# A change to a kernel

A Trainium2 kernel in raw Bass. Each change is traced through the code before it is run; then its result is given, and at the end why.

## The inputs

From the reference program:

~~~python
kernel_name = 'mk_perceiver_d2_seqx_r4_64f019'
~~~

The reference program's inputs, by name, type and shape:

~~~text
x: float32 [16, 64, 256]
ctx_1024: float32 [16, 256, 256]
mask_BxS2_ik0: int32 [16, 256]
L0_xattn_ln_l_w: float32 [256]
L0_xattn_ln_l_b: float32 [256]
L0_xattn_ln_c_w: float32 [256]
L0_xattn_ln_c_b: float32 [256]
L0_xattn_Wq: float32 [256, 1024]
L0_xattn_Wkv: float32 [256, 2048]
L0_xattn_Wo: float32 [1024, 256]
L0_xattn_bo: float32 [256]
L0_attn_wq: float32 [256, 64]
L0_attn_bq: float32 [64]
L0_attn_wqc: float32 [64, 128]
L0_attn_bqc: float32 [128]
L0_attn_wqr: float32 [256, 128]
L0_attn_bqr: float32 [128]
L0_attn_wkv: float32 [256, 64]
L0_attn_bkv: float32 [64]
L0_attn_wkr: float32 [256, 128]
L0_attn_bkr: float32 [128]
L0_attn_wkc: float32 [64, 128]
L0_attn_bkc: float32 [128]
L0_attn_wv: float32 [64, 256]
L0_attn_bv: float32 [256]
L0_attn_wo: float32 [256, 256]
L0_attn_bo: float32 [256]
L0_ffn_ln1_g: float32 [256]
L0_ffn_ln1_b: float32 [256]
L0_ffn_ln2_g: float32 [256]
L0_ffn_ln2_b: float32 [256]
L0_ffn_Wq: float32 [256, 256]
L0_ffn_Wk: float32 [256, 256]
L0_ffn_Wv: float32 [256, 256]
L0_ffn_Wo: float32 [256, 256]
L0_ffn_Wg: float32 [256, 8]
L0_ffn_W1: float32 [8, 256, 1024]
L0_ffn_b1: float32 [8, 1024]
L0_ffn_W2: float32 [8, 1024, 256]
L0_ffn_b2: float32 [8, 256]
L1_xattn_Wq: float32 [256, 256]
L1_xattn_bq: float32 [256]
L1_xattn_Wk: float32 [256, 256]
L1_xattn_bk: float32 [256]
L1_xattn_Wv: float32 [256, 256]
L1_xattn_bv: float32 [256]
L1_xattn_Wo: float32 [256, 256]
L1_xattn_bo: float32 [256]
L1_attn_W_Q: float32 [256, 256]
L1_attn_W_K: float32 [256, 256]
L1_attn_W_V: float32 [256, 256]
L1_attn_W_O: float32 [256, 256]
L1_ffn_k0: bool [512, 1024]
L1_ffn_k1: bool [1024, 1024]
L1_ffn_k2: bool [1024, 256]
L1_ffn_s0: float32 []
L1_ffn_s1: float32 []
L1_ffn_s2: float32 []
~~~

## The kernel

This version passes the check below. Parts that the changes do not touch are left out, as marked.

~~~python
from contextlib import ExitStack
import numpy as np
import concourse.bass as bass
from concourse import mybir
F32 = mybir.dt.float32
F32R = mybir.dt.float32r
BF16 = mybir.dt.bfloat16
U8 = mybir.dt.uint8
U32 = mybir.dt.uint32
I32 = mybir.dt.int32
ALU = mybir.AluOpType
ACT = mybir.ActivationFunctionType
AX_X = mybir.AxisListType.X
P = 128
B, N, D, S = 16, 64, 256, 256
T = B * N // P
KD = D // P
H = 16
INNER = 1024
VW = 66
XVW = 18
E, F = 8, 1024
FT = F // P
# ... lines 24 to 36 left out
def build(nc, a, out):
    with ExitStack() as ctx:
        at = [(nc.sbuf_base + 31) // 32 * 32]
        def sb(name, shape, dt=F32):
            size = int(np.prod(shape[1:])) * (1 if dt == U8 else 2 if dt == BF16 else 4)
            here = at[0]
            at[0] += (size + 31) // 32 * 32
            assert at[0] <= nc.sbuf_usable_end, (name, at[0])
            return nc.alloc_sbuf_tensor_at(name, shape, dt, offset=here)
        def sem(name):
            return ctx.enter_context(nc.semaphore(name))
        ps = ctx.enter_context(nc.psum_tensor("ps", [P, 8, 512], F32))
# ... lines 49 to 117 left out
        before = sb("before", [P, P], BF16)
# ... lines 119 to 124 left out
        class X0:
            cin = sb("x0cin", [P, 2, 4, D])
            cn = sb("x0cn", [P, 4, D])
            lat = sb("x0lat", [P, D])
# ... lines 129 to 136 left out
            pT = sb("x0pT", [P, 8, 512])
# ... lines 138 to 140 left out
            attT = sb("x0attT", [P, 8, P])
# ... lines 142 to 149 left out
        h1_at = at[0]
        class SB:
            hT = sb("sa_hT", [P, KD, P])
# ... lines 153 to 158 left out
            neg = sb("sa_neg", [P, 4, 32], BF16)
            negT = sb("sa_negT", [P, P], BF16)
            pT = sb("sa_pT", [P, 4, D])
            rinv = sb("sa_rinv", [P, H])
            att = sb("sa_att", [P, D])
            attT = sb("sa_attT", [P, KD, P])
# ... lines 165 to 196 left out
        maskrow = nc.alloc_sbuf_tensor_at("maskrow", [P, B // 2, S], I32, offset=u_at)
        at[0] = mark1
        ffw0 = sb("ffw0", [P, KD, F], F32R)
        ffw1 = sb("ffw1", [P, FT, F], F32R)
        ffw2 = sb("ffw2", [P, FT, D], F32R)
# ... lines 202 to 208 stand in the diff
            w_lo = sb("x1w_lo", [P, KD, 2, D], F32R)
            latT = sb("x1latT", [P, KD, P])
            qbd = [sb(f"x1qbd{i}", [P, KD, 2, 2, N]) for i in range(2)]
            kT = [sb(f"x1kT{i}", [P, KD, 512]) for i in range(2)]
            v = [sb(f"x1v{i}", [P, 4, H, XVW]) for i in range(2)]
            max = sb("x1max", [P, 2, 4, 2])
            neg = [sb(f"x1neg{i}", [P, 4, 32], BF16) for i in range(2)]
            negT = [sb(f"x1negT{i}", [P, P], BF16) for i in range(2)]
# ... lines 217 to 222 stand in the diff
        fh = [sb(f"fh{i}", [P, 512]) for i in range(2)]
        raw_at = at[0]
        f0 = [sb(f"f0_{i}", [P, FT, 512], F32R) for i in range(2)]
        f1 = [sb("f1_0", [P, FT, 512], F32R), nc.alloc_sbuf_tensor_at("f1_1", [P, FT, 512], F32R, offset=h1_at)]
        raw0, raw1, raw2 = (nc.alloc_sbuf_tensor_at(f"ffraw{i}", [P, k, n], U8, offset=raw_at + o)
                            for i, (k, n, o) in enumerate(((2 * KD, F, 0), (FT, F, 2 * KD * F), (FT, D, (2 * KD + FT) * F))))
# ... lines 229 to 276 left out
        SPANS = ((0, 2 * T), (2 * T, 3 * T))
# ... lines 278 to 292 left out
        for _n in range(-2, 2 * T + 2):
# ... lines 294 to 327 left out
        class Ring:
            def __init__(self, banks, fills, by_dve, fill, by_act_sem, by_dve_sem, more_by_dve=()):
# ... lines 330 to 336 left out
            def bank(self, t, k):
                return self.banks[self.at[t, k] % len(self.banks)]
            def wait_emptied(self, eng, t, k):
                eng.wait_ge(*self.emptied[self.at[t, k]])
            def wait_filled(self, eng, t, k):
                eng.wait_ge(self.fill, self.at[t, k] + 1)
            def wait_free(self, pe, t, k):
                n = self.at[t, k] - len(self.banks)
                if n >= 0:
                    pe.wait_ge(*self.emptied[n])
        class SA:
            fill = sem("sa_fill")
            by_act = sem("sa_by_act")
            by_dve = sem("sa_by_dve")
# ... lines 351 to 359 left out
            neg = sem("sa_neg")
# ... lines 361 to 364 left out
            x_done = sem("sa_x_done")
        class C0:
            fill, by_act, by_dve = SA.fill, SA.by_act, SA.by_dve
# ... lines 368 to 373 left out
            scores = sem("c0_scores")
            exp = sem("c0_exp")
            clip = sem("c0_clip")
            pv = sem("c0_pv")
# ... lines 378 to 380 left out
            x_done = sem("c0_x_done")
        FILLS = [(("x0", 0), k) for k in ("cT0", "cT1", "lat", "q0", "q1") + tuple(f"K{i}" for i in range(4)) + tuple(f"A{g}{par}" for g in range(4) for par in range(2))]
        for t in range(T):
            nxt = t + 1 < T
            FILLS += [(("x0", t), f"v{i}") for i in range(t > 0, 4)]
            FILLS += [(("x0", t + 1), k) for k in ("cT0", "cT1", "lat") if nxt]
            FILLS += [(("x0", t), f"v{i}") for i in range(4, 8)]
            if nxt:
                FILLS += [(("x0", t + 1), k) for k in ("q0", "q1")] + [(("x0", t), "T0")]
                FILLS += [(("x0", t + 1), f"A{g}{par}") for g in range(3) for par in range(2)] + [(("x0", t + 1), "v0"), (("x0", t), "T1")]
# ... lines 391 to 399 stand in the diff
                    return [(m, k)] if routed(_lo, m) else []
                FILLS += _at(_n, "neg")
                FILLS += _at(_n + 2, *(("lat", "rope", "qkc") if is_mla(_n + 2) else ("k", "q"))) + _at(_n - 1, "pv")
# ... lines 403 to 408 stand in the diff
        def bank_of(t, k):
            return RS.bank(("x0", t), k)
        def wait_emptied(eng, t, k):
            RS.wait_emptied(eng, ("x0", t), k)
        def wait_filled(eng, t, k):
            RS.wait_filled(eng, ("x0", t), k)
        def wait_bank(pe, t, k):
            RS.wait_free(pe, ("x0", t), k)
        S_BANK, PV_BANK = (4, 5), 6
        def pe_x0(pe):
            g = X0
            def fill_cT(t, i):
                if i == 0:
                    pe.wait_ge(ln_done, 2 * t + 2)
                wait_bank(pe, t, f"cT{i}")
                dst = bank_of(t, f"cT{i}")
                for tok in range(4):
                    last = nc.tensor.transpose(dst[:, tok * P:tok * P + P], g.cn[:, tok, i * P:i * P + P], ident)
                last.then_inc(C0.fill, 1)
            def fill_lat(t):
                wait_bank(pe, t, "lat")
                dst = bank_of(t, "lat")
                for i in range(KD):
                    last = nc.tensor.transpose(dst[:, i * P:i * P + P], g.lat[:, i * P:i * P + P], ident)
                last.then_inc(C0.fill, 1)
            def fill_q(t, i):
                if i == 0:
                    if t == 0:
                        pe.wait_ge(ld["x0q"], 16)
                    wait_emptied(pe, t, "lat")
# ... lines 439 to 445 left out
                last.then_inc(C0.fill, 1)
            def fill_K(i):
# ... lines 448 to 455 left out
                last.then_inc(C0.fill, 1)
            def fill_A(t, gr):
# ... lines 458 to 467 left out
                for j in range(4):
                    for par in range(2):
# ... lines 470 to 472 left out
                        if j == 3:
                            last.then_inc(C0.fill, 1)
            def fill_v(t, i):
# ... lines 476 to 482 left out
                hi, lo = g.cT_hi[t % 2], g.cT_lo[t % 2]
# ... lines 484 to 488 left out
            def scores(t, u):
# ... lines 490 to 495 left out
                hi, lo = g.cT_hi[t % 2], g.cT_lo[t % 2]
# ... lines 497 to 519 left out
            def fill_T(t, pg):
                pe.wait_ge(C0.att, 2 * t + pg + 1)
                wait_bank(pe, t, f"T{pg}")
                dst = bank_of(t, f"T{pg}")
                for j in range(4):
                    last = nc.tensor.transpose(dst[:, j * P:j * P + P], g.att[:, 4 * pg + j, :], ident)
                last.then_inc(C0.fill, 1)
            def fill_y(t):
# ... lines 528 to 544 left out
            for t in range(T):
                nxt = t + 1 < T
# ... lines 547 to 572 left out
        def act_x0(act):
# ... lines 574 to 577 left out
            def lat(t):
                wait_filled(act, t, "lat")
                for i in range(KD):
                    last = nc.scalar.activation(g.latT[:, i, :], bank_of(t, "lat")[:, i * P:i * P + P], ACT.Identity,
                                                bias=vec("ln_l_b", i), scale=vec("ln_l_w", i))
                last.then_inc(C0.by_act, 1)
            def q(t):
                wait_filled(act, t, "q0")
                nc.scalar.activation(g.qT[:, 0:4, :], bank_of(t, "q0"), ACT.Copy).then_inc(C0.by_act, 1)
# ... lines 587 to 595 left out
            def v(t, i):
                wait_filled(act, t, f"v{i}")
                nc.scalar.activation(g.v[:, i // 2, 0:8, 0:64], bank_of(t, f"v{i}").rearrange("p (h d) -> p h d", h=8), ACT.Copy).then_inc(C0.by_act, 1)
# ... lines 599 to 601 left out
            def attT(t):
                wait_filled(act, t, "T0")
                nc.scalar.activation(g.attT[:, 0:4, :], bank_of(t, "T0"), ACT.Copy).then_inc(C0.by_act, 1)
# ... lines 605 to 614 left out
            for t in range(T):
                nxt = t + 1 < T
# ... lines 617 to 650 left out
        def dve_x0(dve):
            g = X0
            def norm(t, part):
# ... lines 654 to 671 left out
                nc.vector.tensor_scalar(g.cT[:, 1, :], bank_of(t, "cT1"), vec("ln_c_w", 1), vec("ln_c_b", 1), ALU.mult, ALU.add).then_inc(C0.by_dve, 1)
# ... lines 673 to 677 left out
            def q(t):
                wait_filled(dve, t, "q1")
                nc.vector.tensor_copy(g.qT[:, 4:8, :], bank_of(t, "q1")).then_inc(C0.by_dve, 1)
# ... lines 681 to 690 left out
            def v(t, i):
                wait_filled(dve, t, f"v{i}")
                nc.vector.tensor_copy(g.v[:, i // 2, 8:16, 0:64], bank_of(t, f"v{i}").rearrange("p (h d) -> p h d", h=8)).then_inc(C0.by_dve, 1)
            def attend(t, pg):
                n = 2 * t + pg
                dve.wait_ge(C0.pv, n + 1)
                pv = ps[:, PV_BANK:PV_BANK + 2, 0:4 * VW].rearrange("p a (j d) -> p a j d", j=4)
                nc.vector.reciprocal(g.rinv[:, :, :], pv[:, :, :, 64]).then_inc(C0.rinv, 1)
                dve.wait_ge(C0.rinv, n + 1)
                nc.vector.tensor_tensor(g.att[:, 4 * pg:4 * pg + 4, :].rearrange("p j (a d) -> p a j d", a=2), pv[:, :, :, 0:64],
                                        g.rinv[:, :, :].rearrange("p a (j o) -> p a j o", o=1).broadcast_to((P, 2, 4, 64)), ALU.mult).then_inc(C0.att, 1)
            def attT(t):
                wait_filled(dve, t, "T1")
                nc.vector.tensor_copy(g.attT[:, 4:8, :], bank_of(t, "T1")).then_inc(C0.by_dve, 1)
            def residual(t):
# ... lines 706 to 709 left out
                nc.vector.tensor_tensor(xt, xt, rows[:, 0, :], ALU.add).then_inc(C0.x_done, 1)
                dve.wait_ge(C0.x_done, t + 1)
# ... lines 712 to 728 left out
            for t in range(T):
                nxt, more = t + 1 < T, t + 2 < T
# ... lines 731 to 757 left out
        def pool_x0(pool):
            g = X0
            low, high = float(np.exp(np.float32(-11.0))), float(np.exp(np.float32(11.0)))
            def clip(t, u):
                pool.wait_ge(C0.exp, 8 * t + u + 1)
                nc.gpsimd.tensor_scalar(g.pT[:, u, :], g.pT[:, u, :], high, low, ALU.min, ALU.max).then_inc(C0.clip, 1)
# ... lines 764 to 770 left out
            for t in range(T):
                for u in range(8):
                    clip(t, u)
                    if u == 3 and t + 2 < T:
                        ln_rstd_pool(pool, 5, 2 * t + 4)
                    if u == 5 and t + 2 < T:
# ... lines 777 to 785 stand in the diff
            cT_hi = sem("c1_cT_hi")
            s_ps = sem("c1_s_ps")
            max = sem("c1_max")
            neg_hi = sem("c1_neg_hi")
            neg = sem("c1_neg")
            e_ps = sem("c1_e_ps")
            exp = sem("c1_exp")
# ... lines 793 to 807 stand in the diff
            def fill_cT(t, i):
                if i == 0:
                    pe.wait_ge(ld_ctx[1][t % 2], 16 * (t // 2) + 16)
                R1.wait_free(pe, t, f"cT{i}")
                for tok in range(4):
                    last = nc.tensor.transpose(R1.bank(t, f"cT{i}")[:, tok * P:tok * P + P], g.cin[:, t % 2, tok, i * P:i * P + P], ident)
                last.then_inc(C1.fill, 1)
            def fill_lat(t):
                pe.wait_ge(rn_done, ROW_BASE["x1"] + t + 1)
                R1.wait_free(pe, t, "lat")
                for i in range(KD):
                    last = nc.tensor.transpose(R1.bank(t, "lat")[:, i * P:i * P + P], h[:, i * P:i * P + P], ident)
                last.then_inc(C1.fill, 1)
            def fill_q(t):
                R1.wait_emptied(pe, t, "lat")
# ... lines 823 to 827 left out
                last.then_inc(C1.fill, 1)
            def fill_k(t, i):
                if i == 0:
                    if t == 0:
                        pe.wait_ge(C1.w_lo, 1)
                    R1.wait_emptied(pe, t, "cT0")
                    R1.wait_emptied(pe, t, "cT1")
# ... lines 835 to 839 left out
                last.then_inc(C1.fill, 1)
            def fill_v(t, i):
# ... lines 842 to 848 left out
                last.then_inc(C1.fill, 1)
# ... lines 850 to 856 left out
            def scores(t, b):
                quad_free(t, b, False)
                if b == 0:
                    R1.wait_emptied(pe, t, "q")
                    R1.wait_emptied(pe, t, "k0")
                    R1.wait_emptied(pe, t, "k1")
# ... lines 863 to 873 left out
            def fill_neg(t, b):
                pe.wait_ge(C1.neg, 2 * t + b + 1)
                R1.wait_free(pe, t, f"neg{b}")
                nc.tensor.transpose(R1.bank(t, f"neg{b}")[:, 0:N].bitcast(BF16), g.neg[b][:, :, :].rearrange("p r c -> p (r c)"), identb[:, :]).then_inc(C1.fill, 1)
            def exponents(t, b):
                R1.wait_emptied(pe, t, f"neg{b}")
# ... lines 880 to 892 left out
            def fill_pv(t):
# ... lines 894 to 896 left out
                R1.wait_emptied(pe, t, "v0")
                R1.wait_emptied(pe, t, "v1")
                R1.wait_free(pe, t, "pv")
# ... lines 900 to 903 left out
                            last = nc.tensor.matmul(R1.bank(t, "pv")[64 * b:64 * b + 64, hd * XVW:hd * XVW + XVW],
                                                    g.pT[:, b, kt, r, hf, par * N:par * N + N], g.v[t % 2][:, 2 * b + kt, hd, :],
                                                    start=(kt == 0), stop=(kt == 1), skip_group_check=True)
                last.then_inc(C1.fill, 1)
            def fill_T(t):
                R1.wait_emptied(pe, t, "pv")
                R1.wait_free(pe, t, "T")
                for i in range(KD):
                    last = nc.tensor.transpose(R1.bank(t, "T")[:, i * P:i * P + P], g.att[:, i * P:i * P + P], ident)
                last.then_inc(C1.fill, 1)
            def fill_y(t):
                R1.wait_emptied(pe, t, "T")
                R1.wait_free(pe, t, "y")
                for k in range(KD):
                    last = nc.tensor.matmul(R1.bank(t, "y")[:, 0:D], g.attT[:, k, :], xw[:, k, 3, :], start=(k == 0), stop=(k == KD - 1))
                last.then_inc(C1.fill, 1)
            pe.wait_ge(ld["xw"], 64)
            fill_cT(0, 0)
            fill_cT(0, 1)
            fill_k(0, 0)
            fill_k(0, 1)
            fill_v(0, 0)
# ... lines 926 to 960 stand in the diff
                R1.wait_filled(act, t, f"cT{i}")
                if t > 0:
                    R1.wait_filled(act, t - 1, "v1")
                nc.scalar.activation(g.cT_hi[:, i, :], R1.bank(t, f"cT{i}"), ACT.Copy).then_inc(C1.cT_hi, 1)
            def lat(t):
                R1.wait_filled(act, t, "lat")
                nc.scalar.activation(g.latT[:, :, :], R1.bank(t, "lat")[:, 0:D], ACT.Copy).then_inc(C1.by_act, 1)
            def k(t):
                R1.wait_filled(act, t, "k0")
                nc.scalar.activation(g.kT[t % 2][:, 0, :], R1.bank(t, "k0"), ACT.Identity, bias=vec("xbk", 0)).then_inc(C1.by_act, 1)
            def v(t):
                R1.wait_filled(act, t, "v0")
                nc.scalar.activation(g.v[t % 2][:, 0:2, :, 0:16], R1.bank(t, "v0").rearrange("p (k h d) -> p k h d", k=2, d=16), ACT.Copy).then_inc(C1.by_act, 1)
            def neg(t, b):
                R1.wait_filled(act, t, f"neg{b}")
                nc.scalar.activation(g.negT[b][:, :], R1.bank(t, f"neg{b}")[:, 0:N].bitcast(BF16), ACT.Copy).then_inc(C1.by_act, 1)
            def exps(t, b):
                act.wait_ge(C1.e_ps, 2 * t + b + 1)
                if t > 0:
                    R1.wait_filled(act, t - 1, "pv")
# ... lines 981 to 983 left out
            def attT(t):
                R1.wait_filled(act, t, "T")
                for i in range(KD):
                    last = nc.scalar.activation(g.attT[:, i, :], R1.bank(t, "T")[:, i * P:i * P + P], ACT.Identity, bias=vec("xbv", i))
                last.then_inc(C1.by_act, 1)
            act.wait_ge(ld["xw"], 64)
            nc.scalar.activation(g.w_hi[:, :, :, :], xw[:, :, 1:3, :], ACT.Copy).then_inc(C1.w_hi, 1)
            cT_upper(0, 0)
            cT_upper(0, 1)
# ... lines 993 to 1015 stand in the diff
                dve.wait_ge(C1.cT_hi, 2 * t + i + 1)
                nc.vector.tensor_tensor(g.cT_lo[:, i, :], R1.bank(t, f"cT{i}"), g.cT_hi[:, i, :].bitcast(F32), ALU.subtract).then_inc(C1.by_dve, 1)
            def norm(t):
                if t > 0:
                    R1.wait_filled(dve, t - 1, "lat")
                row_apply(dve, t, x[:, t, :], [h[:, :]], "x1")
            def q(t):
# ... lines 1023 to 1029 left out
                last.then_inc(C1.by_dve, 1)
            def k(t):
                R1.wait_filled(dve, t, "k1")
                nc.vector.tensor_scalar(g.kT[t % 2][:, 1, :], R1.bank(t, "k1"), vec("xbk", 1), None, ALU.add).then_inc(C1.by_dve, 1)
            def v(t):
                R1.wait_filled(dve, t, "v1")
                nc.vector.tensor_copy(g.v[t % 2][:, 2:4, :, 0:16], R1.bank(t, "v1").rearrange("p (k h d) -> p k h d", k=2, d=16)).then_inc(C1.by_dve, 1)
            def maximum(t, b):
# ... lines 1038 to 1041 left out
                if t > 0:
                    R1.wait_filled(dve, t - 1, f"neg{b}")
                nc.vector.tensor_scalar(g.neg[b][:, :, 0:2], g.max[:, b, :, :], -1.0, None, ALU.mult).then_inc(C1.neg_hi, 1)
                dve.wait_ge(C1.neg_hi, n + 1)
                nc.vector.scalar_tensor_tensor(g.neg[b][:, :, 2:4], g.max[:, b, :, :], -1.0, g.neg[b][:, :, 0:2], ALU.mult, ALU.subtract).then_inc(C1.neg, 1)
            def attend(t):
                R1.wait_filled(dve, t, "pv")
                if t > 0:
                    R1.wait_filled(dve, t - 1, "T")
                pv = R1.bank(t, "pv")[:, 0:H * XVW].rearrange("p (h d) -> p h d", h=H)
                nc.vector.reciprocal(g.rinv[:, :], pv[:, :, 16]).then_inc(C1.rinv, 1)
                dve.wait_ge(C1.rinv, t + 1)
                nc.vector.tensor_tensor(g.att[:, :].rearrange("p (h d) -> p h d", h=H), pv[:, :, 0:16],
                                        g.rinv[:, :].rearrange("p (h o) -> p h o", o=1).broadcast_to((P, H, 16)), ALU.mult).then_inc(C1.by_dve, 1)
            def residual(t):
                xt = x[:, t, :]
                R1.wait_filled(dve, t, "y")
                nc.vector.tensor_tensor(xt, R1.bank(t, "y")[:, 0:D], xt, ALU.add).then_inc(C1.by_dve, 1)
                R1.wait_emptied(dve, t, "y")
                nc.vector.tensor_tensor(xt, xt, rows[:, 2, :], ALU.add).then_inc(C1.x_done, 1)
                dve.wait_ge(C1.x_done, t + 1)
# ... lines 1063 to 1074 left out
            cT_lower(0, 0)
            cT_lower(0, 1)
            k(0)
            v(0)
            combine(0)
            combine(1)
# ... lines 1081 to 1107 stand in the diff
            for phase, t in X1_ROWS:
                row_rstd(pool, t, X1_ROWS[phase, t] % 2, phase, X1_ROWS[phase, t])
# ... lines 1110 to 1116 stand in the diff
                return w_sq[0 if ITEMS[n][0] == "ffn" else 1]
            def fill_hT(n):
                pe.wait_ge(rn_done, ROW_APPLIED[n])
                RS.wait_free(pe, n, "hT")
                for k in range(KD):
                    last = nc.tensor.transpose(RS.bank(n, "hT")[:, k * P:k * P + P], h[:, k * P:k * P + P], ident)
                last.then_inc(SA.fill, 1)
            def fill_lat(n):
                RS.wait_emptied(pe, n, "hT")
                RS.wait_free(pe, n, "lat")
                for k in range(KD):
                    last = nc.tensor.matmul(RS.bank(n, "lat")[:, 0:P], w_mla[:, k, 0:P], g.hT[:, k, :], start=(k == 0), stop=(k == 1))
                last.then_inc(SA.fill, 1)
            def fill_rope(n):
# ... lines 1131 to 1135 left out
                last.then_inc(SA.fill, 1)
            def fill_qkc(n):
                RS.wait_emptied(pe, n, "lat")
# ... lines 1139 to 1141 left out
                last.then_inc(SA.fill, 1)
            def fill_qk(n, what):
                if what == "k":
                    RS.wait_emptied(pe, n, "hT")
# ... lines 1146 to 1150 left out
                last.then_inc(SA.fill, 1)
            def fill_v(n):
# ... lines 1153 to 1158 left out
                last.then_inc(SA.fill, 1)
            def scores(n):
# ... lines 1161 to 1187 left out
            def fill_neg(n):
                pe.wait_ge(SA.neg, n + 1)
                RS.wait_free(pe, n, "neg")
                nc.tensor.transpose(RS.bank(n, "neg")[:, 0:N].bitcast(BF16), g.neg[:, :, :].rearrange("p r c -> p (r c)"), identb[:, :]).then_inc(SA.fill, 1)
            def exponents(n):
# ... lines 1193 to 1212 left out
            def fill_pv(n, hf):
                if hf == 0:
                    pe.wait_ge(SA.exp, n + 1)
                    RS.wait_emptied(pe, n, "v")
                    RS.wait_free(pe, n, "pv")
# ... lines 1218 to 1222 left out
                        last = nc.tensor.matmul(RS.bank(n, "pv")[rows_b, hd * XVW:hd * XVW + XVW], g.pT[rows_b, r, at_p:at_p + N], g.v[n % 3][rows_b, hd, :],
                                                start=True, stop=True, skip_group_check=True)
                if hf == 1:
                    last.then_inc(SA.fill, 1)
            def fill_T(n):
                RS.wait_emptied(pe, n, "pv")
                RS.wait_free(pe, n, "T")
                for k in range(KD):
                    last = nc.tensor.transpose(RS.bank(n, "T")[:, k * P:k * P + P], g.att[:, k * P:k * P + P], ident)
                last.then_inc(SA.fill, 1)
            def fill_y(n):
                RS.wait_emptied(pe, n, "T")
                RS.wait_free(pe, n, "y")
                for k in range(KD):
                    w = w_mlao[:, k, :] if ITEMS[n][0] == "mla" else square(n)[:, k, 3, :]
                    last = nc.tensor.matmul(RS.bank(n, "y")[:, 0:D], g.attT[:, k, :], w, start=(k == 0), stop=(k == 1))
                last.then_inc(SA.fill, 1)
            def fill_mT(n):
# ... lines 1241 to 1244 left out
                last.then_inc(SA.fill, 1)
            def fill_router(n):
# ... lines 1247 to 1250 left out
                last.then_inc(SA.fill, 1)
            def fill_rank(n):
# ... lines 1253 to 1259 left out
                nc.tensor.matmul(dst[:, E:2 * E], ones[:, :], picked_to[:, t, :], start=True, stop=True, skip_group_check=True).then_inc(SA.fill, 1)
            pe.wait_ge(SA.ready, span + 1)
            if span == 0:
                pe.wait_ge(ld["wg"], 16)
                pe.wait_ge(pool_setup, 7)
# ... lines 1265 to 1271 stand in the diff
                fill_rope(lo)
                x0_values(T - 1, 1)
                fill_qkc(lo)
                fill_v(lo)
                x0_T(T - 1, 1)
                fill_hT(lo + 1)
# ... lines 1278 to 1285 stand in the diff
                if is_mla(n + 2):
                    fill_lat(n + 2)
                    if ahead:
                        scores(n + 1)
                    fill_rope(n + 2)
                    if back:
                        fill_pv(n - 1, 0)
# ... lines 1293 to 1312 left out
                if here:
                    exponents(n)
                if back:
                    fill_y(n - 1)
                if n + 3 < hi:
                    fill_hT(n + 3)
                if routed(span, n - 2):
# ... lines 1320 to 1326 stand in the diff
                RS.wait_filled(act, n, "hT")
                bank = RS.bank(n, "hT")
                if ITEMS[n][0] == "ffn":
                    for k in range(KD):
                        last = nc.scalar.activation(g.hT[:, k, :], bank[:, k * P:k * P + P], ACT.Identity, bias=vec("ln1_b", k), scale=vec("ln1_g", k))
                else:
                    last = nc.scalar.activation(g.hT[:, :, :], bank[:, 0:D].rearrange("p (k n) -> p k n", k=KD), ACT.Copy)
                last.then_inc(SA.by_act, 1)
            def lat(n):
                RS.wait_filled(act, n, "lat")
                nc.scalar.activation(g.cqkvT[:, :], RS.bank(n, "lat")[:, 0:P], ACT.Gelu, bias=vec("bqkv")).then_inc(SA.by_act, 1)
            def qkc(n):
# ... lines 1339 to 1343 left out
                nc.scalar.activation(g.kT[n % 3][:, 0, :], bank[:, P:2 * P], ACT.Gelu, bias=vec("bkc")).then_inc(SA.by_act, 1)
# ... lines 1345 to 1349 left out
            def q(n):
                RS.wait_filled(act, n, "q")
                for par in range(2):
                    last = nc.scalar.activation(g.qbd[n % 3][:, :, :, par, :], RS.bank(n, "q")[:, 0:D].rearrange("p (k b n) -> p k b n", k=2, b=2), ACT.Copy,
                                                scale=par_of[:, par:par + 1])
                last.then_inc(SA.by_act, 1)
            def v(n):
                RS.wait_filled(act, n, "v")
                nc.scalar.activation(g.v[n % 3][:, :, 0:16], RS.bank(n, "v")[:, 0:D].rearrange("p (h d) -> p h d", h=H), ACT.Copy).then_inc(SA.by_act, 1)
            def neg(n):
                RS.wait_filled(act, n, "neg")
                nc.scalar.activation(g.negT[:, :], RS.bank(n, "neg")[:, 0:N].bitcast(BF16), ACT.Copy).then_inc(SA.by_act, 1)
            def exps(n):
                act.wait_ge(SA.e_ps, n + 1)
                nc.scalar.activation(g.pT[:, :, :], QS[:, :, 0:D], ACT.Exp, scale=0.25).then_inc(SA.exp, 1)
            def attT(n):
# ... lines 1366 to 1370 left out
                else:
                    last = nc.scalar.activation(g.attT[:, :, :], bank[:, 0:D].rearrange("p (k n) -> p k n", k=KD), ACT.Copy)
                last.then_inc(SA.by_act, 1)
            def mT(n):
                RS.wait_filled(act, n, "mT")
                for k in range(KD):
                    last = nc.scalar.activation(g.mT[:, k, :], RS.bank(n, "mT")[:, k * P:k * P + P], ACT.Identity, bias=vec("ln2_b", k), scale=vec("ln2_g", k))
                last.then_inc(SA.by_act, 1)
# ... lines 1379 to 1393 stand in the diff
                if is_mla(n + 2):
                    lat(n + 2)
# ... lines 1396 to 1401 left out
                if back:
                    attT(n - 1)
                if here:
                    exps(n)
                if n + 3 < hi:
                    hT(n + 3)
                if routed(span, n - 2):
# ... lines 1409 to 1417 stand in the diff
                stage, t = ITEMS[n]
                if n > lo:
                    RS.wait_filled(dve, n - 1, "hT")
                row_apply(dve, t, x[:, t, :], [u[:, t, :], h[:, :]] if stage == "ffn" else [h[:, :]], stage)
            def rotate(n):
# ... lines 1423 to 1426 left out
                last.then_inc(SA.by_dve, 1)
# ... lines 1428 to 1430 left out
            def v(n):
                RS.wait_filled(dve, n, "v")
                nc.vector.tensor_copy(g.v[n % 3][:, :, 0:16], RS.bank(n, "v")[:, 0:D].rearrange("p (h d) -> p h d", h=H)).then_inc(SA.by_dve, 1)
            def k(n):
                RS.wait_filled(dve, n, "k")
                nc.vector.tensor_copy(g.kT[n % 3][:, :, :], RS.bank(n, "k")[:, 0:D].rearrange("p (k n) -> p k n", k=KD)).then_inc(SA.by_dve, 1)
            def maximum(n):
# ... lines 1438 to 1440 left out
                if n > lo:
                    RS.wait_filled(dve, n - 1, "neg")
                nc.vector.tensor_scalar(g.neg[:, :, 0:4], g.max[:, :, :], -1.0, None, ALU.mult).then_inc(SA.neg_hi, 1)
                dve.wait_ge(SA.neg_hi, n + 1)
                nc.vector.scalar_tensor_tensor(g.neg[:, :, 4:8], g.max[:, :, :], -1.0, g.neg[:, :, 0:4], ALU.mult, ALU.subtract).then_inc(SA.neg, 1)
            def attend(n):
                RS.wait_filled(dve, n, "pv")
                if n > lo:
                    RS.wait_filled(dve, n - 1, "T")
                pv = RS.bank(n, "pv")[:, 0:H * XVW].rearrange("p (h d) -> p h d", h=H)
                nc.vector.reciprocal(g.rinv[:, :], pv[:, :, 16]).then_inc(SA.rinv, 1)
                dve.wait_ge(SA.rinv, n + 1)
                nc.vector.tensor_tensor(g.att[:, :].rearrange("p (h d) -> p h d", h=H), pv[:, :, 0:16],
                                        g.rinv[:, :].rearrange("p (h o) -> p h o", o=1).broadcast_to((P, H, 16)), ALU.mult).then_inc(SA.by_dve, 1)
            def residual(n):
# ... lines 1456 to 1460 left out
                nc.vector.tensor_tensor(dst, RS.bank(n, "y")[:, 0:D], dst, ALU.add).then_inc(SA.by_dve, 1)
                RS.wait_emptied(dve, n, "y")
                idx = ROWS[NEXT[stage], t]
                row_statistics(dve, dst, idx % 2, idx)
            def moe_norm(n):
# ... lines 1466 to 1487 stand in the diff
                if is_mla(n + 2):
                    rotate(n + 2)
                elif front:
                    k(n + 2)
                if back:
                    attend(n - 1)
                if routed(span, n - 4) or routed(span, n - 3):
# ... lines 1495 to 1509 left out
        def pool_self(pool, span):
            lo, hi = SPANS[span]
# ... lines 1512 to 1515 left out
            def add_u(n):
# ... lines 1517 to 1519 left out
                nc.gpsimd.tensor_tensor(x[:, t, :], x[:, t, :], u[:, t, :], ALU.add).then_inc(SA.x_done, 1)
# ... lines 1521 to 1546 left out
        class MO:
# ... lines 1548 to 1569 left out
            hi = sem("mo_hi")
# ... lines 1571 to 1667 left out
        def expert_part(b, i):
            s = b % 2
            hi, lo, w, sl = ((ew1_hi, ew1_lo, ew1, slice(i, i + 1)), (ew2_hi, ew2_lo, ew2, slice(4 * i - 8, 4 * i - 4)))[i // 2]
            return hi[s][:, sl, :], lo[s][:, sl, :], w[s][:, sl, :]
        def expert_upper(act, b, i):
            hi, lo, w = expert_part(b, i)
# ... lines 1674 to 1677 left out
        def expert_lower(dve, b, i):
            hi, lo, w = expert_part(b, i)
            dve.wait_ge(MO.w_hi, 4 * b + i + 1)
            nc.vector.tensor_tensor(lo, w, hi.bitcast(F32), ALU.subtract).then_inc(MO.w_lo_dve, 1)
        def expert_lower_pool(pool, b, i):
            hi, lo, w = expert_part(b, i)
# ... lines 1684 to 1911 left out
        class FF:
# ... lines 1913 to 1921 left out
            hi = sem("ff_hi")
# ... lines 1923 to 1929 left out
        def act_ff_weights(act, t):
            act.wait_ge(ld_ff, 48)
            one = bass.ds(t, 1)
            nc.scalar.activation(ffw1[:, one, :], raw1[:, one, :], ACT.Identity, bias=minus1[:, :], scale=2.0).then_inc(FF.w, 1)
            nc.scalar.activation(ffw2[:, one, :], raw2[:, one, :], ACT.Identity, bias=minus1[:, :], scale=2.0).then_inc(FF.w, 1)
# ... lines 1935 to 1992 left out
        def dve_ff(dve):
# ... lines 1994 to 1997 left out
            def norm(t):
                if t > 1:
                    dve.wait_ge(FF.xT_ps, t - 1)
                row_apply(dve, t, x[:, t, :], [fn[t % 2][:, :]], "mlp")
# ... lines 2002 to 2038 left out
        def _(sp):
# ... lines 2040 to 2132 left out
            for t in range(2, T):
                R1.wait_filled(sp, t - 2, "cT1")
                ctx_tile(1, t, t % 2)
            sp.wait_ge(C1.x_done, T)
# ... lines 2137 to 2147 left out
        def _(pool):
# ... lines 2149 to 2155 left out
            pool.wait_ge(C0.x_done, T)
# ... lines 2157 to 2162 left out
        @block.scalar
        def _(act):
            act.wait_ge(ld["const"], 32)
# ... lines 2166 to 2173 stand in the diff
            dve.wait_ge(ld["const"], 32)
            dve.wait_ge(ld["x"], 16)
            nc.vector.tensor_copy(identb[:, :], ident).then_inc(setup, 1)
# ... lines 2177 to 2179 left out
            nc.vector.tensor_copy(one_row[:, :], row_is[:, 0:1].broadcast_to((P, P)))
            for i in range(2):
                nc.vector.tensor_tensor(pick_row[:, i, :], row_is[:, i:i + 1].broadcast_to((P, P)), row_is[:, 2 + i:3 + i].broadcast_to((P, P)), ALU.add)
# ... lines 2183 to 2190 stand in the diff
            pe.wait_ge(ld["const"], 32)
# ... lines 2192 to 2199 stand in the diff
def _tables(i):
    p = np.arange(P)
    cst = np.zeros((P, C_ALL), np.float32)
# ... lines 2203 to 2241 left out
~~~

## The check

Each version is built for the chip and then run in the instruction-level simulator with its race detector on. The run must end, and the outputs must be finite and agree with the reference within bounds. A version can fail by a data race, a semaphore race, a deadlock, NaN or inf, wrong values, a read of memory that it has not written, or a refusal by the build. The simulator fills memory that was never written with NaN and refuses most reads of bytes that still belong to an earlier tile.

## Change 1, to the kernel above

~~~diff
--- before.py
+++ after.py
@@ -202,7 +202,6 @@
         mark2 = at[0]
         class X1:
             cin = nc.alloc_sbuf_tensor_at("x1cin", [P, 2, 4, D], F32, offset=u_at)
-            pT = nc.alloc_sbuf_tensor_at("x1pT", [P, 2, 2, 4, 2, P], F32, offset=h1_at)
             cT_hi = sb("x1cT_hi", [P, KD, 512], F32R)
             cT_lo = sb("x1cT_lo", [P, KD, 512], F32R)
             w_hi = sb("x1w_hi", [P, KD, 2, D], F32R)
@@ -217,6 +216,7 @@
             rinv = sb("x1rinv", [P, H])
             att = sb("x1att", [P, D])
             attT = sb("x1attT", [P, KD, P])
+            pT = sb("x1pT", [P, 2, 2, 4, 2, P])
         at[0] = mark2
         fxT = [sb(f"fxT{i}", [P, KD, 512], F32R) for i in range(2)]
         fn = [h, sb("fn1", [P, D])]
@@ -391,9 +391,20 @@
                 FILLS += [(("x0", t + 1), f"A3{par}") for par in range(2)] + [(("x0", t), "y")]
             else:
                 FILLS += [(0, "hT"), (("x0", t), "T0"), (0, "lat"), (0, "rope"), (0, "qkc"), (0, "v"), (("x0", t), "T1"), (1, "hT"), (("x0", t), "y")]
+        X1_FILLS = [(("x1", 0), k) for k in ("cT0", "cT1", "k0", "k1", "v0", "v1", "lat", "q")]
+        for t in range(T - 1):
+            X1_FILLS += [(("x1", t - 1), "pv")] * (t > 0) + [(("x1", t + 1), "cT0"), (("x1", t + 1), "cT1"), (("x1", t), "neg0")]
+            X1_FILLS += [(("x1", t - 1), "T")] * (t > 0) + [(("x1", t + 1), "lat"), (("x1", t + 1), "k0"), (("x1", t), "neg1")]
+            X1_FILLS += [(("x1", t + 1), "k1"), (("x1", t + 1), "q")] + [(("x1", t - 1), "y")] * (t > 0)
+            X1_FILLS += [(("x1", t + 1), "v0"), (("x1", t + 1), "v1")]
+        _lo = 2 * T
+        X1_FILLS += [(("x1", T - 2), "pv"), (_lo, "hT"), (("x1", T - 1), "neg0"), (("x1", T - 2), "T"), (_lo, "k"), (_lo, "q"), (("x1", T - 1), "neg1"),
+                     (_lo, "v"), (_lo + 1, "hT"), (("x1", T - 2), "y"), (_lo + 1, "k"), (_lo + 1, "q"), (("x1", T - 1), "pv"), (("x1", T - 1), "T"),
+                     (_lo + 1, "v"), (("x1", T - 1), "y"), (_lo + 2, "hT")]
         for _lo, _hi in SPANS:
-            FILLS += [(_lo, "hT")] * (_lo > 0)
-            for _n in range(_lo - (2 if _lo else 1), _hi + (1 if _lo else 4)):
+            if _lo:
+                FILLS += X1_FILLS
+            for _n in range(_lo - (0 if _lo else 1), _hi + (1 if _lo else 4)):
                 def _at(m, *kinds):
                     return [(m, k) for k in kinds if _lo <= m < _hi]
                 def _routed(m, k):
@@ -403,6 +414,7 @@
                 FILLS += _routed(_n - 3, "router") + _at(_n + 2, "v") + _at(_n - 1, "T", "y")
                 FILLS += _at(_n + 3, "hT") + _routed(_n - 2, "mT") + _routed(_n - 3, "rank")
         _more = [(n, "v") for n, (k, _) in enumerate(ITEMS) if k == "mla"] + [(n, k) for n, k in FILLS if k[0] == "A"]
+        _more += [(("x1", t), k) for t in range(T) for k in ("cT0", "q")]
         RS = Ring([ps[:, i, :] for i in range(4)], FILLS, ("cT1", "q1", "K1", "K3", "v1", "v3", "v5", "v7", "T1", "rope", "k", "pv", "y", "router", "rank"),
                   SA.fill, SA.by_act, SA.by_dve, _more)
         QS = ps[:, 4:8, :]
@@ -777,9 +789,7 @@
                         ln_rstd_pool(pool, 1, 2 * t + 5)
                 row_rstd(pool, t, t % 2, "mla", t)
         class C1:
-            fill = sem("c1_fill")
-            by_act = sem("c1_by_act")
-            by_dve = sem("c1_by_dve")
+            fill, by_act, by_dve = SA.fill, SA.by_act, SA.by_dve
             w_hi = sem("c1_w_hi")
             w_lo = sem("c1_w_lo")
             ones = sem("c1_ones")
@@ -793,15 +803,15 @@
             rinv = sem("c1_rinv")
             y_add = sem("c1_y_add")
             x_done = sem("c1_x_done")
-        X1_FILLS = [(0, k) for k in ("cT0", "cT1", "k0", "k1", "v0", "v1", "lat", "q")]
-        for t in range(T):
-            nxt, old = t + 1 < T, t > 0
-            X1_FILLS += [(t - 1, "pv")] * old + [(t + 1, "cT0"), (t + 1, "cT1")] * nxt
-            X1_FILLS += [(t, "neg0")] + [(t - 1, "T")] * old + [(t + 1, "lat"), (t + 1, "k0")] * nxt + [(t, "neg1")]
-            X1_FILLS += [(t + 1, "k1"), (t + 1, "q")] * nxt + [(t - 1, "y")] * old
-            X1_FILLS += [(t + 1, "v0"), (t + 1, "v1")] * nxt
-        X1_FILLS += [(T - 1, k) for k in ("pv", "T", "y")]
-        R1 = Ring([ps[:, i, :] for i in range(4)], X1_FILLS, ("cT0", "cT1", "q", "k1", "v1", "pv", "y"), C1.fill, C1.by_act, C1.by_dve)
+        class R1:
+            def bank(t, k):
+                return RS.bank(("x1", t), k)
+            def wait_emptied(eng, t, k):
+                RS.wait_emptied(eng, ("x1", t), k)
+            def wait_filled(eng, t, k):
+                RS.wait_filled(eng, ("x1", t), k)
+            def wait_free(pe, t, k):
+                RS.wait_free(pe, ("x1", t), k)
         Q1 = ps[:, 4:8, :]
         def pe_x1(pe):
             g = X1
@@ -926,35 +936,29 @@
             fill_v(0, 1)
             fill_lat(0)
             fill_q(0)
-            for t in range(T):
-                nxt, old = t + 1 < T, t > 0
+            for t in range(T - 1):
+                old = t > 0
                 scores(t, 0)
                 if old:
                     fill_pv(t - 1)
-                if nxt:
-                    fill_cT(t + 1, 0)
-                    fill_cT(t + 1, 1)
+                fill_cT(t + 1, 0)
+                fill_cT(t + 1, 1)
                 scores(t, 1)
                 fill_neg(t, 0)
                 if old:
                     fill_T(t - 1)
-                if nxt:
-                    fill_lat(t + 1)
-                    fill_k(t + 1, 0)
+                fill_lat(t + 1)
+                fill_k(t + 1, 0)
                 fill_neg(t, 1)
                 exponents(t, 0)
-                if nxt:
-                    fill_k(t + 1, 1)
-                    fill_q(t + 1)
+                fill_k(t + 1, 1)
+                fill_q(t + 1)
                 if old:
                     fill_y(t - 1)
                 exponents(t, 1)
-                if nxt:
-                    fill_v(t + 1, 0)
-                    fill_v(t + 1, 1)
-            fill_pv(T - 1)
-            fill_T(T - 1)
-            fill_y(T - 1)
+                fill_v(t + 1, 0)
+                fill_v(t + 1, 1)
+            return scores, fill_pv, fill_neg, fill_T, exponents, fill_y
         def act_x1(act):
             g = X1
             def cT_upper(t, i):
@@ -993,23 +997,19 @@
             k(0)
             v(0)
             lat(0)
-            for t in range(T):
-                nxt, old = t + 1 < T, t > 0
-                if nxt:
-                    cT_upper(t + 1, 0)
-                    cT_upper(t + 1, 1)
+            for t in range(T - 1):
+                cT_upper(t + 1, 0)
+                cT_upper(t + 1, 1)
                 neg(t, 0)
-                if old:
+                if t > 0:
                     attT(t - 1)
-                if nxt:
-                    lat(t + 1)
-                    k(t + 1)
+                lat(t + 1)
+                k(t + 1)
                 neg(t, 1)
                 exps(t, 0)
                 exps(t, 1)
-                if nxt:
-                    v(t + 1)
-            attT(T - 1)
+                v(t + 1)
+            return neg, attT, exps
         def dve_x1(dve):
             g = X1
             def cT_lower(t, i):
@@ -1081,27 +1081,22 @@
             norm(0)
             q(0)
             dve.wait_ge(C1.ones, 1)
-            for t in range(T):
-                nxt, old = t + 1 < T, t > 0
+            for t in range(T - 1):
                 maximum(t, 0)
-                if old:
+                if t > 0:
                     attend(t - 1)
-                if nxt:
-                    norm(t + 1)
-                    cT_lower(t + 1, 0)
-                    cT_lower(t + 1, 1)
+                norm(t + 1)
+                cT_lower(t + 1, 0)
+                cT_lower(t + 1, 1)
                 maximum(t, 1)
                 if t + 2 < T:
                     combine(t + 2)
-                if nxt:
-                    k(t + 1)
-                    q(t + 1)
-                if old:
+                k(t + 1)
+                q(t + 1)
+                if t > 0:
                     residual(t - 1)
-                if nxt:
-                    v(t + 1)
-            attend(T - 1)
-            residual(T - 1)
+                v(t + 1)
+            return maximum, attend, residual
         def pool_x1(pool):
             for t in range(4):
                 moe_collect(pool, t)
@@ -1110,7 +1105,7 @@
                 if phase == "x1" and t + 4 < T:
                     moe_collect(pool, t + 4)
         y_at = ctx_views(a["ctx_1024"])
-        def pe_self(pe, span, x0=None):
+        def pe_self(pe, span, last):
             lo, hi = SPANS[span]
             g = SB
             def square(n):
@@ -1265,7 +1260,7 @@
                 pe.wait_ge(SA.tables, 2)
                 pe.wait_ge(ld["mla"], 160)
                 pe.wait_ge(ld["sq0"], 64)
-                x0_values, x0_T, x0_y = x0
+                x0_values, x0_T, x0_y = last
                 fill_hT(lo)
                 x0_T(T - 1, 0)
                 fill_lat(lo)
@@ -1278,8 +1273,31 @@
                 x0_y(T - 1)
             else:
                 pe.wait_ge(ld["sq1"], 64)
+                x1_scores, x1_pv, x1_neg, x1_T, x1_exponents, x1_y = last
+                t = T - 1
+                x1_scores(t, 0)
+                x1_pv(t - 1)
                 fill_hT(lo)
-            for n in range(lo - (1, 2)[span], hi + (4, 1)[span]):
+                x1_scores(t, 1)
+                x1_neg(t, 0)
+                x1_T(t - 1)
+                fill_qk(lo, "k")
+                fill_qk(lo, "q")
+                x1_neg(t, 1)
+                x1_exponents(t, 0)
+                fill_v(lo)
+                fill_hT(lo + 1)
+                x1_y(t - 1)
+                x1_exponents(t, 1)
+                fill_qk(lo + 1, "k")
+                fill_qk(lo + 1, "q")
+                x1_pv(t)
+                scores(lo)
+                x1_T(t)
+                fill_v(lo + 1)
+                x1_y(t)
+                fill_hT(lo + 2)
+            for n in range(lo - (1, 0)[span], hi + (4, 1)[span]):
                 here, ahead, front, back = lo <= n < hi, lo <= n + 1 < hi, n + 2 < hi, lo <= n - 1 < hi
                 if here:
                     fill_neg(n)
@@ -1320,7 +1338,7 @@
                     fill_mT(n - 2)
                 if routed(span, n - 3):
                     fill_rank(n - 3)
-        def act_self(act, span, x0_attT=None):
+        def act_self(act, span, last):
             lo, hi = SPANS[span]
             g = SB
             def hT(n):
@@ -1379,15 +1397,29 @@
             if span == 0:
                 act.wait_ge(SA.tables, 2)
                 hT(lo)
-                x0_attT(T - 1)
+                last(T - 1)
                 lat(lo)
                 qkc(lo)
                 rope(lo)
                 hT(lo + 1)
             else:
                 act.wait_ge(pool_setup, 9)
+                x1_neg, x1_attT, x1_exps = last
+                t = T - 1
                 hT(lo)
-            for n in range(lo - (1, 2)[span], hi + (2, 1)[span]):
+                x1_neg(t, 0)
+                x1_attT(t - 1)
+                q(lo)
+                x1_neg(t, 1)
+                x1_exps(t, 0)
+                v(lo)
+                hT(lo + 1)
+                x1_exps(t, 1)
+                q(lo + 1)
+                x1_attT(t)
+                v(lo + 1)
+                hT(lo + 2)
+            for n in range(lo - (1, 0)[span], hi + (2, 1)[span]):
                 here, front, back = lo <= n < hi, n + 2 < hi, lo <= n - 1 < hi
                 if here:
                     neg(n)
@@ -1409,9 +1441,11 @@
                     mT(n - 2)
                 if span == 0 and 2 <= n < 10:
                     expert_upper(act, (n - 2) // 4, (n - 2) % 4)
-                if span == 1 and n > lo:
-                    act_ff_weights(act, n - 1 - lo)
-        def dve_self(dve, span, x0=None):
+                if span == 1 and n > lo + 1:
+                    act_ff_weights(act, n - 2 - lo)
+                if n == hi and span == 1:
+                    act_ff_weights(act, FT - 1)
+        def dve_self(dve, span, last):
             lo, hi = SPANS[span]
             g = SB
             def norm(n):
@@ -1466,22 +1500,36 @@
                 t = ITEMS[n][1]
                 dve.wait_ge(SA.x_done, t + 1)
                 row_apply(dve, t, u[:, t, :], [u[:, t, :]], "moe")
-            if span == 1:
-                dve.wait_ge(C1.x_done, T)
             for i in range(3):
                 nc.vector.memset(g.v[i][:, :, 16:XVW], 1.0)
             nc.vector.memset(g.neg[:, :, :], 0.0).then_inc(SA.ready, 1)
+            if span == 1:
+                R1.wait_filled(dve, T - 1, "lat")
             norm(lo)
             dve.wait_ge(SA.ready, span + 1)
             if span == 0:
-                x0_attend, x0_attT, x0_residual = x0
+                x0_attend, x0_attT, x0_residual = last
                 rotate(lo)
                 x0_attend(T - 1, 1)
                 v(lo)
                 norm(lo + 1)
                 x0_attT(T - 1)
                 x0_residual(T - 1)
-            for n in range(lo - (1, 2)[span], hi + (4, 1)[span]):
+            else:
+                x1_maximum, x1_attend, x1_residual = last
+                t = T - 1
+                x1_maximum(t, 0)
+                x1_attend(t - 1)
+                x1_maximum(t, 1)
+                norm(lo + 1)
+                k(lo)
+                x1_residual(t - 1)
+                k(lo + 1)
+                x1_attend(t)
+                maximum(lo)
+                norm(lo + 2)
+                x1_residual(t)
+            for n in range(lo - (1, 0)[span], hi + (4, 1)[span]):
                 ahead, front, back = lo <= n + 1 < hi, n + 2 < hi, lo <= n - 1 < hi
                 if ahead:
                     maximum(n + 1)
@@ -2166,8 +2214,8 @@
             x0_attT = act_x0(act)
             act_self(act, 0, x0_attT)
             act_moe(act)
-            act_x1(act)
-            act_self(act, 1)
+            x1 = act_x1(act)
+            act_self(act, 1, x1)
             act_ff(act)
         @block.vector
         def _(dve):
@@ -2183,8 +2231,8 @@
             x0 = dve_x0(dve)
             dve_self(dve, 0, x0)
             dve_moe(dve)
-            dve_x1(dve)
-            dve_self(dve, 1)
+            x1 = dve_x1(dve)
+            dve_self(dve, 1, x1)
             dve_ff(dve)
         @block.tensor
         def _(pe):
@@ -2192,8 +2240,8 @@
             x0 = pe_x0(pe)
             pe_self(pe, 0, x0)
             pe_moe(pe)
-            pe_x1(pe)
-            pe_self(pe, 1)
+            x1 = pe_x1(pe)
+            pe_self(pe, 1, x1)
             pe_ff(pe)
 def ctx_views(ctx):
     return ctx.rearrange("b s d -> (b s) d").rearrange("(t k p) d -> t p k d", k=4, p=P)
~~~

### Trace

1. Hunks in order.
- X1: `pT` moves from `offset=h1_at` to `sb("x1pT", [P, 2, 2, 4, 2, P])` above mark2.
- FILLS: the x1 fills join the shared list, interleaved at their end with items 16, 17 and 18. The span loop starts at `_lo` for span 1.
- `_more`: adds `(("x1", t), k)` for `"cT0"` and `"q"`.
- C1: `fill`, `by_act`, `by_dve` become SA's. R1 becomes a wrapper over RS, banks 0 to 3.
- pe_x1, act_x1, dve_x1: the loops run t = 0..6 and return closures for t = 7.
- pe_self, act_self, dve_self: span 1 gets a merged prologue and the loop starts at 16. The act_ff_weights indices shift, and `dve.wait_ge(C1.x_done, T)` becomes a wait on x1 lat of t = 7.
- Blocks: returns are passed through.

2. Space. X1 in bytes per partition:
- cT_hi, cT_lo, w_hi and w_lo: 16384
- latT 1024, qbd 4096, kT 8192, v 9216
- max 64, neg 512, negT 512, rinv 64, att 1024, attT 1024
- pT: 4096 floats = 16384

The sum is 58496. From the same mark2, the FF tensors take fxT 8192, fn1 1024, fh 4096, f0 32768 and f1_0 16384, which is 62464. The X1 top is therefore below a top that `sb` already accepts. No refusal for space.

3. Does the new pT place collide with raw0..raw2? These start at mark2+13312 and span 14336 bytes, so they cover mostly X1 operands and stop at 27648, before pT at 42112. Their loader sits behind `sp.wait_ge(C1.x_done, T)` in the printed part. x_done reaches 8 in `x1_residual(t)`, after the last PE, ACT and DVE uses of X1. The exact load lines are left out.

4. Does SB at h1_at still clash? The DVE memsets of `g.v` and `g.neg` now run while x1 t = 7 is alive. X1 no longer has a tensor at h1_at, which is why pT moved. `h` is rewritten by `norm(lo)`, and the new `R1.wait_filled(dve, T - 1, "lat")` orders that after the transposes reading it. That one closes.

5. Shared ring order on PE, tail. PE issues: pv6, hT16, neg0, T6, k16, q16, neg1, v16, hT17, y6, k17, q17, pv7, T7, v17, y7, hT18. The list has pv6, hT16, neg0, T6, k16, q16, neg1, v16, hT17, y6, k17, q17, pv7, T7, v17, y7, hT18. Equal.

6. ACT order, tail: hT16, neg0, T6, q16, neg1, v16, hT17, q17, T7, v17, hT18. Filtering the list gives the same. DVE: pv6, k16, y6, k17, pv7, y7, also the same.

7. act_ff_weights: `n > lo + 1` gives n = 18..24, indices 0..6, and at n = 24 the extra call uses FT-1 = 7. All eight are converted.

8. Which engine empties each x1 fill, by label and in fact? The old Ring had `("cT0", "cT1", "q", "k1", "v1", "pv", "y")`. RS has the tuple `("cT1", "q1", "K1", "K3", "v1", "v3", "v5", "v7", "T1", "rope", "k", "pv", "y", "router", "rank")`, and `_more` adds x1 "cT0" and "q". Matching one by one:
- cT0: in `_more`.
- cT1, v1, pv, y: in the tuple.
- q: in `_more`.
- k1: the tuple has "K1" (x0's name, upper case) and "k", and `_more` has neither form. "k1" is in neither place.

The body lines of Ring.__init__ are left out. Its arguments give only `by_dve` names and `more_by_dve` pairs to decide the emptier, and x0's separate "K1" entry and the old R1's own "k1" entry show names are given exactly. So ("x1", t) "k1" is labelled as ACT's.

9. Who increments in fact? In dve_x1, `nc.vector.tensor_scalar(g.kT[t % 2][:, 1, :], R1.bank(t, "k1"), ...).then_inc(C1.by_dve, 1)`. ACT's `k(t)` empties only k0. Nothing on ACT ever counts k1.

10. First trip by numbers. Let a and d be the by_act and by_dve totals before x1, and i the ring index of cT0. The order is cT0, cT1, k0, k1, v0, v1, lat, q. Assigned targets:
- cT0: d+1
- cT1: d+2
- k0: a+1
- k1: a+2
- v0: a+3
- v1: d+3
- lat: a+4
- q: d+4

Real increments: ACT k0, v0, lat give a+1, a+2, a+3. DVE cT0, cT1, k1, v1, q give d+1 to d+5.

11. PE walk. Fills i..i+3 wait for the emptying of the four previous span-0 fills, then `fill_k(0,0)` waits for cT0 and cT1, d+1 and d+2, both met. `fill_v(0,0)` at i+4 frees cT0, and `fill_v(0,1)` at i+5 frees cT1. `fill_lat(0)` at i+6 frees k0, target a+1, met by ACT's `k(0)`. Its wait on rn_done comes from `norm(0)`, which DVE runs after combine. Then `fill_q(0)` does `R1.wait_emptied(pe, t, "lat")`, that is by_act >= a+4.

12. Can ACT reach a+4? ACT issues `k(0)`, `v(0)`, `lat(0)`: a+3. The loop then calls `cT_upper(1, 0)`, which waits for the fill of cT0 of t = 1. PE issues that fill only after `fill_q(0)` and `scores(0, 0)`. ACT's next by_act increment is `neg(0, 0)`, later still. So PE waits on ACT for a+4 and ACT waits on PE for a fill. DVE's `q(0)` waits for the q fill as well. Pool and the sync queue do not touch by_act in printed lines.

13. Could something be met earlier? The span-0 fill order is unchanged, since `range(_lo - 1, _hi + 4)` remains for `_lo` = 0 and the new entries stand after it, so x0 and span 0 keep their counts. The start bank of x1 is now i mod 4 rather than 0. pe_moe's last use of PSUM is left out, so a bank still read by MoE when cT0 is written cannot be excluded or shown. A surplus of by_dve in step 10 makes later waits too weak (for example q at d+4 is met by v1), yet PE stops before `scores(0, 0)` uses that.

14. Weighing. The certain fault is the missing "k1" label: by_act stays at a+3 against a wait for a+4 on every schedule. The possible bank overlap after MoE ranks below it, as nothing printed shows it. Forecast: the run stops with PE at `fill_q(0)` and ACT at `cT_upper(1, 0)`, a deadlock.

Verdict before the run: it deadlocks (chance of passing: 3 in 100).

### Result

The version deadlocked.

~~~text
DeadlockException: Deadlock detected!
simulate(): machine quiescent with 11 timeline(s) still parked — deadlock:
  Core 0: PE waits for ACT, ACT waits for PE.
  The program has branches, so an instruction said to be still to come may never run.
  Core 0: PE is stuck at I-12171 (EventSemaphore, just before kernel.py:836): sa_by_act (Sem147) is 157 and must be >= 158. ACT I-2620 (Activation, kernel.py:980) would add 1, but comes 4 instructions after I-2614, where ACT is stuck; 84 more instructions would add to it.
  Core 0: ACT is stuck at I-2614 (EventSemaphore, just before kernel.py:968): sa_fill (Sem146) is 363 and must be >= 365. PE I-12175 (Matmult, kernel.py:836) would add 1, but comes 4 instructions after I-12171, where PE is stuck; 160 more instructions would add to it.
  Core 0: PL is stuck at I-1239 (TensorTensor, kernel.py:307): rn_aggr (Sem140) is 26 and must be >= 27. DVE I-5248 (BNStatsAggregate, kernel.py:303) would add 1, but comes 20 instructions after I-5214, where DVE is stuck; 21 more instructions would add to it.
~~~

## Trying a fix

Steps 8 to 12 found it. PE's `sa_by_act` 157 of 158 is a+3 against a+4 in `fill_q(0)`; ACT's `sa_fill` 363 of 365 is `cT_upper(1, 0)`. The new `_more` line omits x1's "k1", which DVE empties, so the label belongs there.

~~~diff
--- before.py
+++ after.py
@@ -415,5 +415,5 @@
                 FILLS += _at(_n + 3, "hT") + _routed(_n - 2, "mT") + _routed(_n - 3, "rank")
         _more = [(n, "v") for n, (k, _) in enumerate(ITEMS) if k == "mla"] + [(n, k) for n, k in FILLS if k[0] == "A"]
-        _more += [(("x1", t), k) for t in range(T) for k in ("cT0", "q")]
+        _more += [(("x1", t), k) for t in range(T) for k in ("cT0", "k1", "q")]
         RS = Ring([ps[:, i, :] for i in range(4)], FILLS, ("cT1", "q1", "K1", "K3", "v1", "v3", "v5", "v7", "T1", "rope", "k", "pv", "y", "router", "rank"),
                   SA.fill, SA.by_act, SA.by_dve, _more)
~~~

With "k1" counted for DVE, x1's `lat` target becomes a+3, or 157, and `q` becomes d+5, as the engines really count. The loops and the tail match the list in order. `sa_fill` 363 after seven x1 fills puts cT0 at index 356, bank 0 as before. What remains is risk from left-out lines: what MoE keeps where `x1pT` now lies, and the early memsets. Chance of passing: 72 in 100.

The patched version passed the check.

The pass confirms the missing "k1" label and shows that no second fault stood behind it in the simulator; the patched version was not run on a chip. The forecast's doubts about MoE's use of the `x1pT` place and about the early memsets rested on left-out lines, and neither appeared. The patch cures the fault: it mends the emptying count and gives up nothing of the merged ring. The printed lines show no other x1 fill with a wrong label.

## Why change 1 failed

The rule comes from the code: a semaphore target must be counted on the engine that increments it. Before the change, the old `R1` had its own list of DVE-emptied names, with "k1" in it, and its own three `C1` semaphores, so its labels agreed with the increments. A chip would hang too, as the Trainium skill's page "Debugging Trainium Hangs" describes for an unsatisfiable set of semaphore waits (not run).

The trace in hindsight. Steps 8 to 12 decided it, and they hold. The message gives a = 154 and i = 356. One clause of step 13 is false: it says that the start bank of x1 is now i mod 4 "rather than 0", but 356 mod 4 is 0, so x1 still starts at bank 0. The forecast does not rest on it.

Step 8 inferred exact name matching because the body of `Ring.__init__` is left out; the message and the patched version's pass bear it out. Step 13's doubt about a bank still in use after MoE rested on left-out lines; the patched version keeps the same fill order and bank sequence and passes, so the simulator shows no such overlap. Step 3's left-out raw loads stand unchanged there too. The weak DVE waits of step 13 go away with the repair, since k1 then counts on DVE.

To carry over. When fills move from one ring into a shared ring that takes its emptying engine from a name list, match every moved name letter by letter against the new list and against the engine that really increments; here "K1" and "k" did not cover "k1".
